# A change to a kernel

A Trainium2 kernel in raw Bass. Each change is traced through the code before it is run; then its result is given, and at the end why.

## The inputs

From the reference program:

~~~python
kernel_name = 'mk_cond_resid_d4_seqx_r8_717b29'
~~~

The reference program's inputs, by name, type and shape:

~~~text
x: float32 [32, 32, 512]
itok_B_0_15: int32 [32]
itok_B_0_2: int32 [32]
itok_B_3_7: int32 [32]
itok_Bx16_0_63: int32 [32, 16]
itok_B_207_1644: int32 [32]
L0_cond_weights: float32 [16, 32, 32]
L1_cond_W: float32 [512, 512]
L1_cond_lora_A: float32 [5, 512, 32]
L1_cond_lora_B_w: float32 [512, 32]
L2_cond_weight: float32 [8, 512, 512]
L3_cond_Wq: float32 [4096, 512]
L3_cond_Wk: float32 [1024, 512]
L3_cond_Wv: float32 [1024, 512]
L3_cond_Wo: float32 [512, 4096]
L3_cond_q_norm_w: float32 [128]
L3_cond_k_norm_w: float32 [128]
L3_cond_k_cache: float32 [64, 32, 8, 128]
L3_cond_v_cache: float32 [64, 32, 8, 128]
~~~

## The kernel

This version passes the check below. Parts that the changes do not touch are left out, as marked.

~~~python
from contextlib import ExitStack
import concourse.bass as bass
import numpy as np
from concourse import mybir
F32 = mybir.dt.float32
F32R = mybir.dt.float32r
I32 = mybir.dt.int32
ALU = mybir.AluOpType
ACT = mybir.ActivationFunctionType
AX_X = mybir.AxisListType.X
P = 128
BANK = 512
B, S, H = 32, 32, 512
TOK = B * S
TT = TOK // P
BT = P // S
KC = H // P
NS0 = 16
NL, R = 5, 32
LR = NL * R
NE = 8
D, HQ, HK = 128, 32, 8
REP = HQ // HK
QW = REP * D
WE = QW + 2 * D
QK = QW + D
PAGES, PS, NPP = 64, 32, 16
L = NPP * PS
KEYS = L + S
NCH = L // P
PPT = P // PS
ST = REP * S + S
THETA, EPS = 10000.0, 1e-6
SCALE = float(1.0 / np.sqrt(D))
HALF = D // 2
MASKED = 1e30
MAGIC = 1.5 * 2.0**23
TWO_PI_HI = 6.28125
TWO_PI_LO = float(2.0 * np.pi - TWO_PI_HI)
PI_IN = float(np.nextafter(np.float32(np.pi), np.float32(0.0)))
def f32(ap):
    return ap.bitcast(F32)
class Bench:
    def __init__(self, nc, ctx, prefix):
        self.nc, self.ctx, self.prefix = nc, ctx, prefix
    def sb(self, name, shape, dt=F32):
        return self.ctx.enter_context(self.nc.sbuf_tensor(f"{self.prefix}_{name}", shape, dt))
    def psum(self, name, shape):
        return self.ctx.enter_context(self.nc.psum_tensor(f"{self.prefix}_{name}", shape, F32))
    def sem(self, name):
        return self.ctx.enter_context(self.nc.semaphore(f"{self.prefix}_{name}"))
def three_pass(pe, out, w_hi, w_lo, x_hi, x_lo, first, last):
    pe.matmul(out, w_lo, x_hi, start=first, stop=False)
    pe.matmul(out, w_hi, x_lo, start=False, stop=False)
    return pe.matmul(out, w_hi, x_hi, start=False, stop=last)
def stage_rope(nc, inp, tabs):
    with ExitStack() as ctx:
        m = Bench(nc, ctx, "rope")
# ... lines 59 to 79 left out
            def _(sp):
                sp.dma_start(inv[:], inp["rope_inv_freq"].partition_broadcast(P)).then_inc(landed, 16)
                sp.dma_start(w[:, 0, :], inp["L3_cond_q_norm_w"].partition_broadcast(P)).then_inc(landed, 16)
                sp.dma_start(w[:, 1, :], inp["L3_cond_k_norm_w"].partition_broadcast(P)).then_inc(landed, 16)
                sp.dma_start(len_i[:], inp["itok_B_207_1644"].partition_broadcast(P)).then_inc(landed, 16)
            @block.gpsimd
            def _(pool):
                nc.gpsimd.iota(pos_i[:], pattern=[[0, 1]], base=0, channel_multiplier=1).then_inc(iota_done, 1)
# ... lines 88 to 127 left out
            def _(act):
                act.wait_ge(angle, 1)
                nc.scalar.activation(sin[:], red[:], ACT.Sin).then_inc(trig, 1)
                act.wait_ge(angle, 2)
                nc.scalar.activation(cos[:], red[:], ACT.Sin).then_inc(trig, 1)
def stage_layers(nc, inp, ident, xT_hi, xT_lo, x3_d):
    with ExitStack() as ctx:
# ... lines 135 to 154 left out
        XM = BT * (P + S)
        x2m = m.sb("x2m", [P, 2, KC, XM])
        ps = [m.psum(f"ps{i}", [P, BANK]) for i in range(8)]
# ... lines 158 to 204 left out
            def _(sp):
                sp.dma_start(idx[:, 0, :], inp["itok_B_0_15"].rearrange("(a b) -> a b", a=1)).then_inc(idx_in, 16)
                sp.dma_start(idx[:, 1, :], inp["itok_B_3_7"].rearrange("(a b) -> a b", a=1)).then_inc(idx_in, 16)
                sp.dma_start(x[:], inp["x"].rearrange("(t b) c h -> (b c) t h", b=BT)).then_inc(x_in, 16)
                sp.dma_start(w1n[:], inp["L1_cond_W"].rearrange("(o p) i -> p o i", p=P)).then_inc(w1_in, 16)
                for l in range(NL):
                    sp.dma_start(a_n[:, :, l * R:(l + 1) * R],
                                 inp["L1_cond_lora_A"][l].rearrange("(k p) r -> p k r", p=P)).then_inc(small_in, 16)
                sp.dma_start(bw_n[:], inp["L1_cond_lora_B_w"].rearrange("(o p) r -> p o r", p=P)).then_inc(small_in, 16)
                sp.dma_start(lab_i[:], inp["itok_B_0_2"].partition_broadcast(P)).then_inc(small_in, 16)
                for e in range(NE):
                    if e >= 2:
                        sp.wait_ge(written, pos_of[("W2T", (e - 2) * KC + KC - 1)] + 1)
                    sp.dma_start(w2n[:, e % 2], inp["L2_cond_weight"][e].rearrange("(o p) i -> p o i", p=P)).then_inc(w2_in[e % 2], 16)
                for t in range(TT):
                    sp.wait_ge(x_new, 2 * TT + t + 1)
                    sp.dma_start(x3_d[t], x[:, t, :]).then_inc(x3_out, 16)
                sp.wait_ge(x3_out, 16 * TT)
            @block.gpsimd
            def _(pool):
                nc.gpsimd.memset(w0[:], 0.0).then_inc(w0_zero, 1)
                nc.gpsimd.memset(ident[:], 0.0).then_inc(ident_made, 1)
                pool.wait_ge(ident_made, 1)
                nc.gpsimd.affine_select(out=ident[:], in_=ident[:], compare_op=ALU.not_equal, fill=1.0, base=0,
                                        pattern=[[-1, P]], channel_multiplier=1).then_inc(ident_made, 1)
                nc.gpsimd.memset(x2m[:], 0.0).then_inc(x2m_zero, 1)
                nc.gpsimd.iota(lab_of[:], pattern=[[1, NL], [0, R]], base=0, channel_multiplier=0,
                               allow_small_or_imprecise_dtypes=True).then_inc(x2m_zero, 1)
# ... lines 233 to 306 left out
            def _(act):
                act.wait_ge(idx_in, 32)
                act.wait_ge(w0_zero, 1)
                for b in range(B):
                    s = act.value_load(idx[0:1, 0, b:b + 1], min_val=0, max_val=NS0 - 1)
                    t, r = b // BT, slice((b % BT) * S, (b % BT + 1) * S)
                    act.dma_start(w0[r, t, r], inp["L0_cond_weights"][bass.ds(s, 1)].rearrange("a c d -> (a c) d")).then_inc(w0_in, 16)
                for i, u in enumerate(uses):
                    bank, kind, j = ps[i % 8], *u
                    if u in split_no:
                        act.wait_ge(written, i + 1)
                        if kind == "W1T":
                            dst = w1_hi[:, j, :]
                            src = bank[:]
                        else:
                            if kind == "x3T" and j == 0:
                                act.wait_ge(x_new, 2 * TT)
                            dst = xT_hi[:, :, j * P:(j + 1) * P]
                            src = bank[:].rearrange("p (k t) -> p k t", k=KC)
                        act.activation(dst, src, ACT.Copy).then_inc(split_hi, 1)
                    elif kind == "BwT":
                        act.wait_ge(written, i + 1)
                        rows = P if j == 0 else R
                        act.activation(bw_t[0:rows, j, :], bank[0:rows, :], ACT.Copy).then_inc(bw_ready, 1)
                    elif kind == "W2T" and j % 2 == 0:
                        act.wait_ge(written, i + 1)
                        act.activation(w2t[:, j // KC, j % KC, :], bank[:], ACT.Copy).then_inc(w2_act, 1)
# ... lines 334 to 382 left out
                            dst = x2m[:, j % 2, k, :].rearrange("p (b c) -> p b c", c=P + S)[:, :, 0:S]
                            t = v.tensor_copy(dst, bank[:, k * P:(k + 1) * P].rearrange("p (b c) -> p b c", c=S))
                        t.then_inc(x2m_ready, 1)
def stage_project(nc, inp, ident, xT_hi, xT_lo, tabs, qk_d, v_d, kt_d):
    N = HK * TT
    with ExitStack() as ctx:
        m = Bench(nc, ctx, "prj")
# ... lines 390 to 403 left out
        qst = [m.sb(f"qst{i}", [P, BT, ST]) for i in range(2)]
        vst = [m.sb(f"vst{i}", [P, D]) for i in range(4)]
        ps = [m.psum(f"ps{i}", [P, 2 * BANK]) for i in range(2)]
# ... lines 407 to 423 left out
        q_staged = m.sem("q_staged")
        stage_free = m.sem("stage_free")
        kst_free = m.sem("kst_free")
        stored = m.sem("stored")
# ... lines 428 to 431 left out
        WJ = KC + 2
        UNROLL = 2 * TT
        def job_of(c, g, last_head):
            return WJ + c * (WJ + 2) + g - (WJ if last_head else 0)
        def loop(eng, body):
            last = HK // 2 - 1
            with eng.Fori(0, last) as it:
                for j in range(UNROLL):
                    body(it, j, False)
            for j in range(UNROLL):
                body(last, j, True)
        with nc.Block() as block:
            @block.sync
            def _(sp):
# ... lines 446 to 459 left out
                def body(it, j, tail):
                    n, c, t, slot = it * UNROLL + j, it * 2 + j // TT, j % TT, j // TT
                    if t == 0 and not tail:
                        sp.wait_ge(job_t, job_of(c, 0, False))
                        load_w(c + 2, slot)
                    sp.wait_ge(q_staged, n + 3)
                    dst = qk_d[t * BT:(t + 1) * BT, bass.ds(c, 1)].rearrange("b a d x -> d (b a) x")
                    sp.dma_start(dst, qst[j % 2][:]).then_inc(stored, 16)
                    sp.wait_ge(v_staged, n + 1)
                    sp.dma_start(v_d[t, :, bass.ds(c * D, D)], vst[j % 4][:]).then_inc(stored, 16)
                    sp.wait_ge(stored, (n + 1) * 32)
                    sp.sem_inc(stage_free, 1)
                    if t >= TT - 2:
                        u = t % 2
                        k = c * 2 + u
                        last_head = tail and slot == 1
                        sp.wait_ge(job_act, job_of(c, WJ + u, last_head) + 1)
                        sp.wait_ge(job_dve, job_of(c, WJ + u, last_head) + 1)
                        dst = kt_d[bass.ds(k * PPT, PPT)].rearrange("g d x -> d g x")
                        sp.dma_start(dst, kst[u][:].rearrange("p g h t -> p g (h t)")).then_inc(k_stored, 16)
                        if not last_head:
                            load_k(k + 2, u)
                        sp.wait_ge(k_stored, (k + 1) * 16)
                        sp.sem_inc(kst_free, 1)
# ... lines 484 to 512 left out
                def body(it, j, tail):
                    n, c, t, slot = it * UNROLL + j, it * 2 + j // TT, j % TT, j // TT
                    last_head = tail and slot == 1
                    if t >= WJ or not last_head:
                        pe.wait_ge(job_dve, job_of(c, t, last_head))
                        pe.wait_ge(job_act, job_of(c, t, last_head))
                        if t == 0:
                            pe.wait_ge(w_in[1 - slot], (it + 1 + slot) * 48)
                        if t < WJ:
                            weight_job(t, 1 - slot)
                        else:
                            pe.wait_ge(kn_in[t % 2], (c + 1) * 16)
                            cache_job(t % 2)
                    if not (tail and j >= UNROLL - 2):
                        pe.wait_ge(roped, n + 1)
                        pe.wait_ge(v_staged, n + 1)
                        multiply(j + 2)
                    pe.wait_ge(normed, n + 1)
                    pe.wait_ge(q_staged, n + 2)
                    for h in range(REP + 1):
                        o = pt[:, h * P:(h + 1) * P]
                        last = pe.transpose(o, qn[j % 2][:, h * P:(h + 1) * P], ident[:])
                    last.then_inc(turned, 1)
# ... lines 536 to 546 left out
            def _(act):
                act.sem_inc(q_staged, 2)
                for g in range(WJ):
                    hi, _, bank = split_of(g, 0)
                    act.wait_ge(job_t, g + 1)
                    act.activation(hi, bank, ACT.Copy).then_inc(job_act, 1)
                def squares(j, n):
                    act.wait_ge(mm_done, n + 1)
                    if not isinstance(n, int) or n >= 2:
                        act.wait_ge(reduced, n - 1)
                    act.activation(sq[j % 2][:, 0:QW], ps[j % 2][:, 0:QW], ACT.Square).then_inc(q_squared, 1)
                    act.wait_ge(k_roped, n + 1)
                    act.activation(sq[j % 2][:, QW:QK], ps[j % 2][:, QW:QK], ACT.Square).then_inc(squared, 1)
                    if not isinstance(n, int) or n >= 4:
                        act.wait_ge(stage_free, n - 1)
                    act.activation(vst[j % 4][:], ps[j % 2][:, QK:WE], ACT.Copy).then_inc(v_staged, 1)
                squares(0, 0)
                squares(1, 1)
                def body(it, j, tail):
                    n, c, t, slot = it * UNROLL + j, it * 2 + j // TT, j % TT, j // TT
                    last_head = tail and slot == 1
                    if t >= WJ or not last_head:
                        act.wait_ge(job_t, job_of(c, t, last_head) + 1)
                        if t < WJ:
                            hi, _, bank = split_of(t, 1 - slot)
                            act.activation(hi, bank, ACT.Copy).then_inc(job_act, 1)
                        else:
                            act.wait_ge(kst_free, c * 2 + t % 2 + 1)
                            dst, bank = keys_of(0, t % 2)
                            act.activation(dst, bank, ACT.Copy).then_inc(job_act, 1)
                    if not (tail and j >= UNROLL - 2):
                        squares(j + 2, n + 2)
                    act.wait_ge(turned, n + 1)
                    act.wait_ge(stage_free, n + 1)
                    q_src = pt[:, 0:QW].rearrange("p (h b t) -> p b h t", h=REP, b=BT)
                    k_src = pt[:, QW:QK].rearrange("p (b t) -> p b t", b=BT)
                    act.activation(qst[j % 2][:, :, 0:REP * S].rearrange("p b (h t) -> p b h t", h=REP), q_src, ACT.Copy)
                    act.activation(qst[j % 2][:, :, REP * S:ST], k_src, ACT.Copy).then_inc(q_staged, 1)
                loop(act, body)
            @block.vector
            def _(dve):
# ... lines 588 to 592 left out
                def rope(j, n):
# ... lines 594 to 607 left out
                    v.tensor_tensor(b[:, :, lo], q[:, :, hi], sn_q[:, t:t + 1, lo].broadcast_to([P, REP, HALF]), ALU.mult)
                    v.tensor_tensor(b[:, :, hi], q[:, :, lo], sn_q[:, t:t + 1, hi].broadcast_to([P, REP, HALF]), ALU.mult).then_inc(roped, 1)
                    dve.wait_ge(squared, n + 1)
                    v.tensor_reduce(ss[s][:], sq[s][:].rearrange("p (h d) -> p h d", h=REP + 1), AX_X, ALU.add).then_inc(reduced, 1)
                rope(0, 0)
                rope(1, 1)
                def body(it, j, tail):
                    n, c, t, slot = it * UNROLL + j, it * 2 + j // TT, j % TT, j // TT
                    last_head = tail and slot == 1
                    if t >= WJ or not last_head:
                        if t < WJ:
                            hi, lo, bank = split_of(t, 1 - slot)
                            dve.wait_ge(job_act, job_of(c, t, last_head) + 1)
                            v.tensor_tensor(lo, bank, f32(hi), ALU.subtract).then_inc(job_dve, 1)
                        else:
                            dve.wait_ge(job_t, job_of(c, t, last_head) + 1)
                            dve.wait_ge(kst_free, c * 2 + t % 2 + 1)
                            dst, bank = keys_of(1, t % 2)
                            v.tensor_copy(dst, bank).then_inc(job_dve, 1)
                    if not (tail and j >= UNROLL - 2):
                        rope(j + 2, n + 2)
                loop(dve, body)
            @block.gpsimd
            def _(pool):
                g = nc.gpsimd
                g.memset(power[:], -0.5)
                g.memset(floor[:], D * EPS).then_inc(pool_step, 1)
                pool.wait_ge(pool_step, 1)
                def body(it, j, tail):
                    n, s = it * UNROLL + j, j % 2
                    pool.wait_ge(roped, n + 1)
                    g.tensor_tensor(ta[s][:], ta[s][:], tb[s][:], ALU.add).then_inc(pool_step, 1)
                    pool.wait_ge(reduced, n + 1)
                    pool.wait_ge(q_staged, n + 1)
                    g.tensor_tensor(rs[s][:], ss[s][:], floor[:], ALU.add).then_inc(pool_step, 1)
                    pool.wait_ge(pool_step, n * 3 + 3)
                    g.tensor_tensor(rstd[s][:], rs[s][:], power[:], ALU.pow).then_inc(pool_step, 1)
                    pool.wait_ge(pool_step, n * 3 + 4)
                    r = rstd[s][:].rearrange("p (h a) -> p h a", a=1).broadcast_to([P, REP + 1, D])
                    rows = lambda x: x[s][:].rearrange("p (h d) -> p h d", h=REP + 1)
                    g.tensor_tensor(rows(qn), rows(ta), r, ALU.mult).then_inc(normed, 1)
                loop(pool, body)
def stage_attend(nc, inp, ident, qk_d, v_d, kt_d, o_d):
    GROUP = 4
    UNROLL = 2 * HK
    N = B * HK
    AHEAD = 3
    with ExitStack() as ctx:
        m = Bench(nc, ctx, "att")
        kT = [m.sb(f"kT{i}", [P, NPP, HK, PS]) for i in range(2)]
        vc = [m.sb(f"vc{i}", [P, NCH, HK * D]) for i in range(2)]
        qk = [m.sb(f"qk{i}", [P, HK, ST]) for i in range(2)]
        vn = [m.sb(f"vn{i}", [S, HK * D]) for i in range(2)]
        table = m.sb("table", [1, B * NPP], I32)
        len_i = m.sb("len_i", [P, B], I32)
        lens = m.sb("lens", [P, B])
        key_no = m.sb("key_no", [P, KEYS])
        mask = [m.sb(f"mask{i}", [P, KEYS]) for i in range(2)]
        neg = [m.sb(f"neg{i}", [P, KEYS]) for i in range(2)]
        nmax = [m.sb(f"nmax{i}", [P, 1]) for i in range(2)]
        prob = [m.sb(f"prob{i}", [P, KEYS]) for i in range(2)]
        total = [m.sb(f"total{i}", [P, 1]) for i in range(2)]
        inv = [m.sb(f"inv{i}", [P, 1]) for i in range(2)]
        pT = m.sb("pT", [P, NCH + 1, P])
        ost = [m.sb(f"ost{i}", [P, HK, P]) for i in range(2)]
        ps = [m.psum(f"ps{i}", [P, 2 * BANK]) for i in range(2)]
        pa = m.psum("pa", [P, BANK])
        pb = m.psum("pb", [P, BANK])
        po = [m.psum(f"po{i}", [P, BANK]) for i in range(2)]
        NA = 2
# ... lines 678 to 680 left out
        kq_in = [m.sem(f"kq_in{i}") for i in range(2)]
        v_in = [m.sem(f"v_in{i}") for i in range(2)]
        numbered = m.sem("numbered")
        masked = m.sem("masked")
        scored = m.sem("scored")
        maxed = m.sem("maxed")
        exped = m.sem("exped")
        inverted = m.sem("inverted")
# ... lines 689 to 693 left out
        o_staged = m.sem("o_staged")
        o_stored = m.sem("o_stored")
        ost_free = m.sem("ost_free")
        v_pages = inp["L3_cond_v_cache"].rearrange("g s h d -> g s (h d)")
        with nc.Block() as block:
            @block.sync
            def _(sp):
                sp.dma_start(table[:], inp["itok_Bx16_0_63"].rearrange("(a b) j -> a (b j)", a=1)).then_inc(table_in, 16)
                sp.dma_start(len_i[:], inp["itok_B_207_1644"].partition_broadcast(P)).then_inc(lens_in, 16)
                sp.wait_ge(table_in, 16)
                sp.sem_inc(ost_free, 2)
                def load(b, slot):
                    sp.dma_start(qk[slot][:], qk_d[bass.ds(b, 1)].rearrange("a h d x -> d (a h) x")).then_inc(kq_in[slot], 16)
                    for j in range(NPP):
                        g = sp.value_load(table[0:1, bass.ds(b * NPP + j, 1)], min_val=0, max_val=PAGES - 1)
                        sp.dma_start(kT[slot][:, j].rearrange("p h t -> p (h t)"),
                                     kt_d[bass.ds(g, 1)].rearrange("a d x -> (a d) x")).then_inc(kq_in[slot], 16)
                load(0, 0)
                load(1, 1)
                def body(it, tail):
                    for slot in range(2):
                        b = it * 2 + slot
                        if not tail:
                            sp.wait_ge(scored, b * HK + HK)
                            load(b + 2, slot)
                        sp.wait_ge(o_staged, (b + 1) * (HK // GROUP) + 2)
                        sp.dma_start(o_d[bass.ds(b, 1)].rearrange("a d x -> (a d) x"),
                                     ost[slot][:].rearrange("p h x -> p (h x)")).then_inc(o_stored, 16)
                        sp.wait_ge(o_stored, (b + 1) * 16)
                        sp.sem_inc(ost_free, 1)
                with sp.Fori(0, B // 2 - 1) as it:
                    body(it, False)
                body(B // 2 - 1, True)
            @block.gpsimd
            def _(pool):
                g = nc.gpsimd
                g.iota(key_no[:, 0:L], pattern=[[1, L]], base=0, channel_multiplier=0,
                       allow_small_or_imprecise_dtypes=True).then_inc(numbered, 1)
                g.memset(key_no[:, L:KEYS], -1.0).then_inc(numbered, 1)
                pool.wait_ge(table_in, 16)
                def load(b, slot):
                    pool.dma_start(vn[slot][:], v_d[bass.ds(b, 1)].rearrange("a s c -> (a s) c")).then_inc(v_in[slot], 16)
                    for j in range(NPP):
                        page = pool.value_load(table[0:1, bass.ds(b * NPP + j, 1)], min_val=0, max_val=PAGES - 1)
                        r = slice(j % PPT * PS, (j % PPT + 1) * PS)
                        pool.dma_start(vc[slot][r, j // PPT, :], v_pages[bass.ds(page, 1)].rearrange("a s c -> (a s) c")).then_inc(v_in[slot], 16)
                load(0, 0)
                load(1, 1)
                with pool.Fori(0, B // 2 - 1) as it:
                    for slot in range(2):
                        b = it * 2 + slot
                        pool.wait_ge(valued, b * HK + HK)
                        load(b + 2, slot)
            @block.tensor
            def _(pe):
                def scores(j, it=None):
                    s, h = j // HK % 2, j % HK
                    q = qk[s][:, h, 0:P]
                    pe.matmul(ps[j % 2][:, 0:L], q, kT[s][:, :, h, :], start=True, stop=True)
                    pe.matmul(ps[j % 2][:, L:KEYS], q, qk[s][:, h, P:ST], start=True, stop=True).then_inc(scored, 1)
                def turn(j):
                    p = prob[j % 2]
                    for c in range(NCH):
                        o = pa[:, c * P:(c + 1) * P] if c < NA else pb[:, (c - NA) * P:(c - NA + 1) * P]
                        pe.transpose(o, p[:, c * P:(c + 1) * P], ident[:])
                    pe.transpose(pb[0:S, (NCH - NA) * P:(NCH - NA + 1) * P], p[:, L:KEYS], ident[:]).then_inc(turned, 1)
                def values(j):
                    s, h = j // HK % 2, j % HK
                    cols = slice(h * D, (h + 1) * D)
                    o = po[j // GROUP % 2][:, j % GROUP * P:(j % GROUP + 1) * P]
                    for c in range(NCH):
                        pe.matmul(o, vc[s][:, c, cols], pT[:, c, :], start=(c == 0), stop=False)
                    pe.matmul(o, vn[s][:, cols], pT[0:S, NCH, :], start=False, stop=True).then_inc(valued, 1)
                pe.wait_ge(kq_in[0], 16 * (NPP + 1))
                scores(0)
                scores(1)
                pe.wait_ge(normed, 1)
                turn(0)
                pe.wait_ge(maxed, 1)
                scores(2)
                def body(it, j, tail):
                    n = it * UNROLL + j
                    b = it * 2 + j // HK
                    pe.wait_ge(out_a, n + 1)
                    pe.wait_ge(out_b, n + 1)
                    if j % GROUP == 0:
                        pe.wait_ge(o_staged, it * (UNROLL // GROUP) + j // GROUP + 1)
                    if j % HK == 0:
                        pe.wait_ge(v_in[j // HK], (it + 1) * 16 * (NPP + 1))
                    values(j)
                    if not (tail and j + 1 >= UNROLL):
                        pe.wait_ge(normed, n + 2)
                        turn(j + 1)
                    if not (tail and j + AHEAD >= UNROLL):
                        pe.wait_ge(maxed, n + 2)
                        if (j + AHEAD) % HK == 0:
                            pe.wait_ge(kq_in[(j + AHEAD) // HK % 2], (it + (j + AHEAD) // UNROLL + 1) * 16 * (NPP + 1))
                        scores(j + AHEAD)
                with pe.Fori(0, B // 2 - 1) as it:
                    for j in range(UNROLL):
                        body(it, j, False)
                for j in range(UNROLL):
                    body(B // 2 - 1, j, True)
            @block.vector
            def _(dve):
                v = nc.vector
                dve.wait_ge(lens_in, 16)
                v.tensor_copy(lens[:], len_i[:]).then_inc(lens_ready, 1)
                def smallest(j):
                    v.tensor_tensor_reduce(neg[j % 2][:], mask[j // HK % 2][:], ps[j % 2][:, 0:KEYS], 1.0, 3.0e38,
                                           ALU.add, ALU.min, nmax[j % 2][:]).then_inc(maxed, 1)
                def make_mask(b, slot):
                    v.tensor_scalar(mask[slot][:], key_no[:], lens[:, bass.ds(b, 1)], MASKED, ALU.is_ge, ALU.mult).then_inc(masked, 1)
                def normalize(j, n, more, b=None, slot=None):
                    if more:
                        dve.wait_ge(scored, n + 2)
                        if b is not None:
                            dve.wait_ge(maxed, n + 1)
                            make_mask(b, slot)
                            dve.wait_ge(masked, b + 1)
                    dve.wait_ge(exped, n + 1)
                    v.reciprocal(inv[j % 2][:], total[j % 2][:]).then_inc(inverted, 1)
                    if more:
                        smallest(j + 1)
                    dve.wait_ge(inverted, n + 1)
                    v.tensor_scalar(prob[j % 2][:], prob[j % 2][:], inv[j % 2][:, 0:1], None, ALU.mult).then_inc(normed, 1)
                dve.wait_ge(numbered, 2)
                dve.wait_ge(lens_ready, 1)
                make_mask(0, 0)
                dve.wait_ge(masked, 1)
                dve.wait_ge(scored, 1)
                smallest(0)
                normalize(0, 0, True)
                def body(it, j, tail):
                    n = it * UNROLL + j
                    dve.wait_ge(turned, n + 1)
                    v.tensor_copy(pT[:, 0:NA, :], pa[:, 0:NA * P].rearrange("p (c q) -> p c q", c=NA)).then_inc(out_a, 1)
                    if not (tail and j + 1 >= UNROLL):
                        more = not (tail and j + 2 >= UNROLL)
                        if more and (j + 2) % HK == 0:
                            normalize(j + 1, n + 1, True, it * 2 + (j + 2) // HK, (j + 2) // HK % 2)
                        else:
                            normalize(j + 1, n + 1, more)
                with dve.Fori(0, B // 2 - 1) as it:
                    for j in range(UNROLL):
                        body(it, j, False)
                for j in range(UNROLL):
                    body(B // 2 - 1, j, True)
            @block.scalar
            def _(act):
                act.sem_inc(o_staged, 2)
                def exps(j, n):
                    act.wait_ge(maxed, n + 1)
                    act.activation(prob[j % 2][:], neg[j % 2][:], ACT.Exp, bias=nmax[j % 2][:, 0:1], scale=-1.0,
                                   accum_out=total[j % 2][:]).then_inc(exped, 1)
                exps(0, 0)
                exps(1, 1)
                def body(it, j, tail):
                    n = it * UNROLL + j
                    act.wait_ge(turned, n + 1)
                    act.activation(pT[:, NA:NCH, :], pb[:, 0:(NCH - NA) * P].rearrange("p (c q) -> p c q", q=P), ACT.Copy)
                    act.activation(pT[0:S, NCH, :], pb[0:S, (NCH - NA) * P:(NCH - NA + 1) * P], ACT.Copy).then_inc(out_b, 1)
                    if not (tail and j + 2 >= UNROLL):
                        exps(j + 2, n + 2)
                    if j % GROUP == GROUP - 1:
                        g = j // GROUP
                        act.wait_ge(valued, n + 1)
                        if g % 2 == 0:
                            act.wait_ge(ost_free, it * 2 + j // HK + 1)
                        act.activation(ost[j // HK][:, g % 2 * GROUP:(g % 2 + 1) * GROUP, :],
                                       po[g % 2][:].rearrange("p (h q) -> p h q", h=GROUP), ACT.Copy).then_inc(o_staged, 1)
                with act.Fori(0, B // 2 - 1) as it:
                    for j in range(UNROLL):
                        body(it, j, False)
                for j in range(UNROLL):
                    body(B // 2 - 1, j, True)
def stage_output(nc, inp, ident, o_d, x3_d, out_d):
    CH = HQ * D // P
    Q = 4
    CQ = CH // Q
    UNROLL = 2 * Q
    SL = 8
    CS = CH // SL
    with ExitStack() as ctx:
# ... lines 878 to 887 left out
        py = [m.psum(f"py{i}", [P, BANK]) for i in range(2)]
# ... lines 889 to 898 left out
        stored = [m.sem(f"stored{i}") for i in range(2)]
        with nc.Block() as block:
            @block.sync
            def _(sp):
                def load_w(s):
                    src = inp["L3_cond_Wo"][:, s * CS * P:(s + 1) * CS * P].rearrange("(o p) e -> p o e", p=P)
                    sp.dma_start(wn[s % 2][:], src).then_inc(w_in[s % 2], 16)
                def load_o(it, i):
                    t, q, s = it * 2 + i // Q, i % Q, i % 2
                    src = o_d[bass.ds(t * BT, BT), :, q * CQ * S:(q + 1) * CQ * S].rearrange("b d x -> d b x")
                    sp.dma_start(o_n[s][:], src).then_inc(o_in[s], 16)
                    if q == 0:
                        x = x3_d[bass.ds(t, 1)].rearrange("a p h -> (a p) h")
                        sp.dma_start(x3[i // Q % 2][:], x).then_inc(x3_in[i // Q % 2], 16)
                for s in range(SL):
                    if s >= 2:
                        sp.wait_ge(w_turned, (s - 1) * CS)
                    load_w(s)
                load_o(0, 0)
                load_o(0, 1)
                def store(t, s):
                    sp.wait_ge(summed, t + 1)
                    sp.dma_start(out_d[bass.ds(t, 1)].rearrange("a p h -> (a p) h"), y[s][:]).then_inc(stored[s], 16)
                def body(it, i, first, tail):
                    u = it * UNROLL + i
                    if not (tail and i + 2 >= UNROLL):
                        sp.wait_ge(o_lo_done, u + 1)
                        if (i + 2) % Q == 0 and not (first and i + 2 == Q):
                            sp.wait_ge(summed, it * 2 + (i + 2) // Q - 1)
                        load_o(it, i + 2)
                    if i % Q == 1 and not (first and i == 1):
                        store(it * 2 + i // Q - 1, (i // Q + 1) % 2)
                for i in range(UNROLL):
                    body(0, i, True, False)
                with sp.Fori(1, TT // 2 - 1) as it:
                    for i in range(UNROLL):
                        body(it, i, False, False)
                for i in range(UNROLL):
                    body(TT // 2 - 1, i, False, True)
                store(TT - 1, (TT - 1) % 2)
                for s in range(2):
                    sp.wait_ge(stored[s], 16 * (TT // 2))
            @block.tensor
            def _(pe):
                for c in range(CH):
                    s = c // CS
                    if c % CS == 0:
                        pe.wait_ge(w_in[s % 2], 16 * (s // 2 + 1))
                    if c >= 4:
                        pe.wait_ge(w_lo, c - 3)
                    for o in range(KC):
                        t = pe.transpose(pw[c % 4][:, o * P:(o + 1) * P], wn[s % 2][:, o, c % CS * P:(c % CS + 1) * P], ident[:])
                    t.then_inc(w_turned, 1)
                pe.wait_ge(w_lo, CH)
                def body(it, i, tail):
                    u, q = it * UNROLL + i, i % Q
                    pe.wait_ge(o_lo_done, u + 1)
                    if q == 0 and not (isinstance(it, int) and it == 0):
                        pe.wait_ge(summed, it * 2 + i // Q - 1)
                    for c in range(CQ):
                        w = q * CQ + c
                        last = three_pass(pe, py[i // Q][:], o_hi[i % 2][:, c, :], o_lo[i % 2][:, c, :], wt_hi[:, w, :],
                                          wt_lo[:, w, :], w == 0, w == CH - 1)
                    last.then_inc(unit_done, 1)
                for i in range(UNROLL):
                    body(0, i, False)
                with pe.Fori(1, TT // 2) as it:
                    for i in range(UNROLL):
                        body(it, i, False)
            @block.scalar
            def _(act):
                for c in range(CH):
                    act.wait_ge(w_turned, c + 1)
                    act.activation(wt_hi[:, c, :], pw[c % 4][:], ACT.Copy).then_inc(w_hi, 1)
                def body(it, i):
                    u = it * UNROLL + i
                    act.wait_ge(o_in[i % 2], (it * (UNROLL // 2) + i // 2 + 1) * 16)
                    if not isinstance(u, int) or u >= 2:
                        act.wait_ge(unit_done, u - 1)
                    src = o_n[i % 2][:].rearrange("p b (c t) -> p c b t", c=CQ)
                    dst = o_hi[i % 2][:].rearrange("p c (b t) -> p c b t", b=BT)
                    act.activation(dst, src, ACT.Copy).then_inc(o_hi_done, 1)
                for i in range(UNROLL):
                    body(0, i)
                with act.Fori(1, TT // 2) as it:
                    for i in range(UNROLL):
                        body(it, i)
            @block.vector
            def _(dve):
                v = nc.vector
                for c in range(CH):
                    dve.wait_ge(w_hi, c + 1)
                    v.tensor_tensor(wt_lo[:, c, :], pw[c % 4][:], f32(wt_hi[:, c, :]), ALU.subtract).then_inc(w_lo, 1)
                def add(t, s, round_of, first):
                    dve.wait_ge(unit_done, t * Q + Q)
                    dve.wait_ge(x3_in[s], (round_of + 1) * 16)
                    if not first:
                        dve.wait_ge(stored[s], round_of * 16)
                    v.tensor_tensor(y[s][:], x3[s][:], py[s][:], ALU.add).then_inc(summed, 1)
                def body(it, i, peeled):
                    u = it * UNROLL + i
                    dve.wait_ge(o_hi_done, u + 1)
                    src = o_n[i % 2][:].rearrange("p b (c t) -> p c b t", c=CQ)
                    dst = o_lo[i % 2][:].rearrange("p c (b t) -> p c b t", b=BT)
                    hi = f32(o_hi[i % 2][:]).rearrange("p c (b t) -> p c b t", b=BT)
                    v.tensor_tensor(dst, src, hi, ALU.subtract).then_inc(o_lo_done, 1)
                    if i == 1 and not peeled:
                        add(it * 2 - 1, 1, it - 1, isinstance(it, int))
                    if i == Q + 1:
                        add(it * 2, 0, it, peeled)
                for i in range(UNROLL):
                    body(0, i, True)
                for i in range(UNROLL):
                    body(1, i, False)
                with dve.Fori(2, TT // 2) as it:
                    for i in range(UNROLL):
                        body(it, i, False)
                add(TT - 1, 1, TT // 2 - 1, False)
def program(nc, inp, out):
    x3_d = nc.dram_tensor("x3_scratch", [TT, P, H], F32).ap()
    qk_d = nc.dram_tensor("qk_scratch", [B, HK, D, ST], F32).ap()
    v_d = nc.dram_tensor("v_scratch", [TT, P, HK * D], F32).ap()
    kt_d = nc.dram_tensor("kt_scratch", [PAGES, D, HK * PS], F32).ap()
    o_d = nc.dram_tensor("o_scratch", [B, D, HK * P], F32).ap()
    with ExitStack() as ctx:
        ident = ctx.enter_context(nc.sbuf_tensor("ident", [P, P], F32))
        with ExitStack() as early:
            xT_hi = early.enter_context(nc.sbuf_tensor("xT_hi", [P, KC, TOK], F32R))
            xT_lo = early.enter_context(nc.sbuf_tensor("xT_lo", [P, KC, TOK], F32R))
            stage_layers(nc, inp, ident, xT_hi, xT_lo, x3_d)
            tabs = [early.enter_context(nc.sbuf_tensor(f"tab{i}", [P, TT, D], F32)) for i in range(4)]
            stage_rope(nc, inp, tabs)
            stage_project(nc, inp, ident, xT_hi, xT_lo, tabs, qk_d, v_d, kt_d)
        v_rows = v_d.rearrange("t (b s) c -> (t b) s c", s=S)
        stage_attend(nc, inp, ident, qk_d, v_rows, kt_d, o_d)
        stage_output(nc, inp, ident, o_d, x3_d, out.rearrange("(t b) s h -> t (b s) h", b=BT))
INPUTS = ["x", "itok_B_0_15", "itok_B_0_2", "itok_B_3_7", "itok_Bx16_0_63", "itok_B_207_1644", "L0_cond_weights",
          "L1_cond_W", "L1_cond_lora_A", "L1_cond_lora_B_w", "L2_cond_weight", "L3_cond_Wq", "L3_cond_Wk", "L3_cond_Wv",
          "L3_cond_Wo", "L3_cond_q_norm_w", "L3_cond_k_norm_w", "L3_cond_k_cache", "L3_cond_v_cache"]
def inverse_frequencies():
    return (np.float32(1.0) / np.power(np.float32(THETA), np.arange(0, D, 2, dtype=np.float32) / np.float32(D))).astype(np.float32)
def kernel(**inputs):
# ... lines 1041 to 1044 left out
    for name in INPUTS + ["rope_inv_freq"]:
        a = inverse_frequencies() if name == "rope_inv_freq" else np.ascontiguousarray(inputs[name])
        arrays[f"in_{name}"] = a
        args[name] = nc.dram_tensor(f"in_{name}", a.shape, mybir.dt.from_np(a.dtype), kind="ExternalInput").ap()
    out = nc.dram_tensor("out", [B, S, H], F32, kind="ExternalOutput").ap()
# ... lines 1050 to 1052 left out
~~~

## The check

Each version is built for the chip and then run in the instruction-level simulator with its race detector on. The run must end, and the outputs must be finite and agree with the reference within bounds. A version can fail by a data race, a semaphore race, a deadlock, NaN or inf, wrong values, a read of memory that it has not written, or a refusal by the build. The simulator fills memory that was never written with NaN and refuses most reads of bytes that still belong to an earlier tile.

## Change 1, to the kernel above

~~~diff
--- before.py
+++ after.py
@@ -29,7 +29,8 @@
 KEYS = L + S
 NCH = L // P
 PPT = P // PS
-ST = REP * S + S
+QS = REP * S
+ST = QS + S
 THETA, EPS = 10000.0, 1e-6
 SCALE = float(1.0 / np.sqrt(D))
 HALF = D // 2
@@ -383,7 +384,7 @@
                             dst = x2m[:, j % 2, k, :].rearrange("p (b c) -> p b c", c=P + S)[:, :, 0:S]
                             t = v.tensor_copy(dst, bank[:, k * P:(k + 1) * P].rearrange("p (b c) -> p b c", c=S))
                         t.then_inc(x2m_ready, 1)
-def stage_project(nc, inp, ident, xT_hi, xT_lo, tabs, qk_d, v_d, kt_d):
+def stage_project(nc, inp, ident, xT_hi, xT_lo, tabs, q_d, k_d, v_d, kt_d):
     N = HK * TT
     with ExitStack() as ctx:
         m = Bench(nc, ctx, "prj")
@@ -463,11 +464,14 @@
                         sp.wait_ge(job_t, job_of(c, 0, False))
                         load_w(c + 2, slot)
                     sp.wait_ge(q_staged, n + 3)
-                    dst = qk_d[t * BT:(t + 1) * BT, bass.ds(c, 1)].rearrange("b a d x -> d (b a) x")
-                    sp.dma_start(dst, qst[j % 2][:]).then_inc(stored, 16)
+                    tile = slice(t * BT, (t + 1) * BT)
+                    sp.dma_start(q_d[tile, bass.ds(c, 1)].rearrange("b a d x -> d (b a) x"),
+                                 qst[j % 2][:, :, 0:QS]).then_inc(stored, 16)
+                    sp.dma_start(k_d[tile, :, bass.ds(c * S, S)].rearrange("b d x -> d b x"),
+                                 qst[j % 2][:, :, QS:ST]).then_inc(stored, 16)
                     sp.wait_ge(v_staged, n + 1)
                     sp.dma_start(v_d[t, :, bass.ds(c * D, D)], vst[j % 4][:]).then_inc(stored, 16)
-                    sp.wait_ge(stored, (n + 1) * 32)
+                    sp.wait_ge(stored, (n + 1) * 48)
                     sp.sem_inc(stage_free, 1)
                     if t >= TT - 2:
                         u = t % 2
@@ -580,8 +584,8 @@
                     act.wait_ge(stage_free, n + 1)
                     q_src = pt[:, 0:QW].rearrange("p (h b t) -> p b h t", h=REP, b=BT)
                     k_src = pt[:, QW:QK].rearrange("p (b t) -> p b t", b=BT)
-                    act.activation(qst[j % 2][:, :, 0:REP * S].rearrange("p b (h t) -> p b h t", h=REP), q_src, ACT.Copy)
-                    act.activation(qst[j % 2][:, :, REP * S:ST], k_src, ACT.Copy).then_inc(q_staged, 1)
+                    act.activation(qst[j % 2][:, :, 0:QS].rearrange("p b (h t) -> p b h t", h=REP), q_src, ACT.Copy)
+                    act.activation(qst[j % 2][:, :, QS:ST], k_src, ACT.Copy).then_inc(q_staged, 1)
                 loop(act, body)
             @block.vector
             def _(dve):
@@ -647,30 +651,34 @@
                     rows = lambda x: x[s][:].rearrange("p (h d) -> p h d", h=REP + 1)
                     g.tensor_tensor(rows(qn), rows(ta), r, ALU.mult).then_inc(normed, 1)
                 loop(pool, body)
-def stage_attend(nc, inp, ident, qk_d, v_d, kt_d, o_d):
+def stage_attend(nc, inp, ident, q_d, k_d, v_d, kt_d, o_d):
     GROUP = 4
     UNROLL = 2 * HK
     N = B * HK
     AHEAD = 3
     with ExitStack() as ctx:
         m = Bench(nc, ctx, "att")
-        kT = [m.sb(f"kT{i}", [P, NPP, HK, PS]) for i in range(2)]
+        PG = NPP + 1
+        PA = (PG + 1) // 2
+        KA, KB = PA * PS, (PG - PA) * PS
+        PAD = 2 * KA
+        kT = [m.sb(f"kT{i}", [P, PG, HK, PS]) for i in range(2)]
         vc = [m.sb(f"vc{i}", [P, NCH, HK * D]) for i in range(2)]
-        qk = [m.sb(f"qk{i}", [P, HK, ST]) for i in range(2)]
+        q = [m.sb(f"q{i}", [P, HK, QS]) for i in range(2)]
         vn = [m.sb(f"vn{i}", [S, HK * D]) for i in range(2)]
         table = m.sb("table", [1, B * NPP], I32)
         len_i = m.sb("len_i", [P, B], I32)
         lens = m.sb("lens", [P, B])
-        key_no = m.sb("key_no", [P, KEYS])
-        mask = [m.sb(f"mask{i}", [P, KEYS]) for i in range(2)]
-        neg = [m.sb(f"neg{i}", [P, KEYS]) for i in range(2)]
+        key_no = m.sb("key_no", [P, PAD])
+        mask = [m.sb(f"mask{i}", [P, PAD]) for i in range(2)]
+        neg = [m.sb(f"neg{i}", [P, PAD]) for i in range(2)]
         nmax = [m.sb(f"nmax{i}", [P, 1]) for i in range(2)]
         prob = [m.sb(f"prob{i}", [P, KEYS]) for i in range(2)]
         total = [m.sb(f"total{i}", [P, 1]) for i in range(2)]
         inv = [m.sb(f"inv{i}", [P, 1]) for i in range(2)]
         pT = m.sb("pT", [P, NCH + 1, P])
         ost = [m.sb(f"ost{i}", [P, HK, P]) for i in range(2)]
-        ps = [m.psum(f"ps{i}", [P, 2 * BANK]) for i in range(2)]
+        ps = [m.psum(f"ps{i}", [P, 2, BANK]) for i in range(2)]
         pa = m.psum("pa", [P, BANK])
         pb = m.psum("pb", [P, BANK])
         po = [m.psum(f"po{i}", [P, BANK]) for i in range(2)]
@@ -681,7 +689,9 @@
         kq_in = [m.sem(f"kq_in{i}") for i in range(2)]
         v_in = [m.sem(f"v_in{i}") for i in range(2)]
         numbered = m.sem("numbered")
+        padded = m.sem("padded")
         masked = m.sem("masked")
+        may_reduce = m.sem("may_reduce")
         scored = m.sem("scored")
         maxed = m.sem("maxed")
         exped = m.sem("exped")
@@ -694,6 +704,9 @@
         o_staged = m.sem("o_staged")
         o_stored = m.sem("o_stored")
         ost_free = m.sem("ost_free")
+        def pages_of(b, engine):
+            return nc.values_load_multi_w_load_instructions(table[0:1, bass.ds(b * NPP, NPP)], engines=[engine],
+                                                            min_val=0, max_val=PAGES - 1)[1]
         v_pages = inp["L3_cond_v_cache"].rearrange("g s h d -> g s (h d)")
         with nc.Block() as block:
             @block.sync
@@ -703,9 +716,10 @@
                 sp.wait_ge(table_in, 16)
                 sp.sem_inc(ost_free, 2)
                 def load(b, slot):
-                    sp.dma_start(qk[slot][:], qk_d[bass.ds(b, 1)].rearrange("a h d x -> d (a h) x")).then_inc(kq_in[slot], 16)
-                    for j in range(NPP):
-                        g = sp.value_load(table[0:1, bass.ds(b * NPP + j, 1)], min_val=0, max_val=PAGES - 1)
+                    sp.dma_start(q[slot][:], q_d[bass.ds(b, 1)].rearrange("a h d x -> d (a h) x")).then_inc(kq_in[slot], 16)
+                    sp.dma_start(kT[slot][:, NPP].rearrange("p h t -> p (h t)"),
+                                 k_d[bass.ds(b, 1)].rearrange("a d x -> (a d) x")).then_inc(kq_in[slot], 16)
+                    for j, g in enumerate(pages_of(b, mybir.EngineType.SP)):
                         sp.dma_start(kT[slot][:, j].rearrange("p h t -> p (h t)"),
                                      kt_d[bass.ds(g, 1)].rearrange("a d x -> (a d) x")).then_inc(kq_in[slot], 16)
                 load(0, 0)
@@ -730,11 +744,11 @@
                 g.iota(key_no[:, 0:L], pattern=[[1, L]], base=0, channel_multiplier=0,
                        allow_small_or_imprecise_dtypes=True).then_inc(numbered, 1)
                 g.memset(key_no[:, L:KEYS], -1.0).then_inc(numbered, 1)
+                g.memset(key_no[:, KEYS:PAD], MASKED).then_inc(numbered, 1)
                 pool.wait_ge(table_in, 16)
                 def load(b, slot):
                     pool.dma_start(vn[slot][:], v_d[bass.ds(b, 1)].rearrange("a s c -> (a s) c")).then_inc(v_in[slot], 16)
-                    for j in range(NPP):
-                        page = pool.value_load(table[0:1, bass.ds(b * NPP + j, 1)], min_val=0, max_val=PAGES - 1)
+                    for j, page in enumerate(pages_of(b, mybir.EngineType.Pool)):
                         r = slice(j % PPT * PS, (j % PPT + 1) * PS)
                         pool.dma_start(vc[slot][r, j // PPT, :], v_pages[bass.ds(page, 1)].rearrange("a s c -> (a s) c")).then_inc(v_in[slot], 16)
                 load(0, 0)
@@ -748,9 +762,8 @@
             def _(pe):
                 def scores(j, it=None):
                     s, h = j // HK % 2, j % HK
-                    q = qk[s][:, h, 0:P]
-                    pe.matmul(ps[j % 2][:, 0:L], q, kT[s][:, :, h, :], start=True, stop=True)
-                    pe.matmul(ps[j % 2][:, L:KEYS], q, qk[s][:, h, P:ST], start=True, stop=True).then_inc(scored, 1)
+                    pe.matmul(ps[j % 2][:, 0, 0:KA], q[s][:, h, :], kT[s][:, 0:PA, h, :], start=True, stop=True)
+                    pe.matmul(ps[j % 2][:, 1, 0:KB], q[s][:, h, :], kT[s][:, PA:PG, h, :], start=True, stop=True).then_inc(scored, 1)
                 def turn(j):
                     p = prob[j % 2]
                     for c in range(NCH):
@@ -764,7 +777,7 @@
                     for c in range(NCH):
                         pe.matmul(o, vc[s][:, c, cols], pT[:, c, :], start=(c == 0), stop=False)
                     pe.matmul(o, vn[s][:, cols], pT[0:S, NCH, :], start=False, stop=True).then_inc(valued, 1)
-                pe.wait_ge(kq_in[0], 16 * (NPP + 1))
+                pe.wait_ge(kq_in[0], 16 * (PG + 1))
                 scores(0)
                 scores(1)
                 pe.wait_ge(normed, 1)
@@ -779,7 +792,7 @@
                     if j % GROUP == 0:
                         pe.wait_ge(o_staged, it * (UNROLL // GROUP) + j // GROUP + 1)
                     if j % HK == 0:
-                        pe.wait_ge(v_in[j // HK], (it + 1) * 16 * (NPP + 1))
+                        pe.wait_ge(v_in[j // HK], (it + 1) * 16 * PG)
                     values(j)
                     if not (tail and j + 1 >= UNROLL):
                         pe.wait_ge(normed, n + 2)
@@ -787,7 +800,7 @@
                     if not (tail and j + AHEAD >= UNROLL):
                         pe.wait_ge(maxed, n + 2)
                         if (j + AHEAD) % HK == 0:
-                            pe.wait_ge(kq_in[(j + AHEAD) // HK % 2], (it + (j + AHEAD) // UNROLL + 1) * 16 * (NPP + 1))
+                            pe.wait_ge(kq_in[(j + AHEAD) // HK % 2], (it + (j + AHEAD) // UNROLL + 1) * 16 * (PG + 1))
                         scores(j + AHEAD)
                 with pe.Fori(0, B // 2 - 1) as it:
                     for j in range(UNROLL):
@@ -800,40 +813,43 @@
                 dve.wait_ge(lens_in, 16)
                 v.tensor_copy(lens[:], len_i[:]).then_inc(lens_ready, 1)
                 def smallest(j):
-                    v.tensor_tensor_reduce(neg[j % 2][:], mask[j // HK % 2][:], ps[j % 2][:, 0:KEYS], 1.0, 3.0e38,
+                    halves = [a.rearrange("p (a k) -> p a k", a=2) for a in (neg[j % 2][:], mask[j // HK % 2][:])]
+                    v.tensor_tensor_reduce(halves[0], halves[1], ps[j % 2][:, :, 0:KA], 1.0, 3.0e38,
                                            ALU.add, ALU.min, nmax[j % 2][:]).then_inc(maxed, 1)
                 def make_mask(b, slot):
                     v.tensor_scalar(mask[slot][:], key_no[:], lens[:, bass.ds(b, 1)], MASKED, ALU.is_ge, ALU.mult).then_inc(masked, 1)
-                def normalize(j, n, more, b=None, slot=None):
-                    if more:
-                        dve.wait_ge(scored, n + 2)
-                        if b is not None:
-                            dve.wait_ge(maxed, n + 1)
-                            make_mask(b, slot)
-                            dve.wait_ge(masked, b + 1)
+                def minimum(j, n, b):
+                    dve.wait_ge(scored, n + 1)
+                    if j % HK == 0:
+                        dve.wait_ge(masked, b + 1)
+                    dve.sem_inc(may_reduce, 1)
+                    smallest(j)
+                def normalize(j, n):
                     dve.wait_ge(exped, n + 1)
                     v.reciprocal(inv[j % 2][:], total[j % 2][:]).then_inc(inverted, 1)
-                    if more:
-                        smallest(j + 1)
                     dve.wait_ge(inverted, n + 1)
                     v.tensor_scalar(prob[j % 2][:], prob[j % 2][:], inv[j % 2][:, 0:1], None, ALU.mult).then_inc(normed, 1)
-                dve.wait_ge(numbered, 2)
+                for i in range(2):
+                    v.memset(ps[i][:, 1, KB:KA], 0.0).then_inc(padded, 1)
+                dve.wait_ge(padded, 2)
+                dve.wait_ge(numbered, 3)
                 dve.wait_ge(lens_ready, 1)
                 make_mask(0, 0)
-                dve.wait_ge(masked, 1)
-                dve.wait_ge(scored, 1)
-                smallest(0)
-                normalize(0, 0, True)
+                make_mask(1, 1)
+                minimum(0, 0, 0)
+                minimum(1, 1, 0)
+                normalize(0, 0)
                 def body(it, j, tail):
                     n = it * UNROLL + j
                     dve.wait_ge(turned, n + 1)
                     v.tensor_copy(pT[:, 0:NA, :], pa[:, 0:NA * P].rearrange("p (c q) -> p c q", c=NA)).then_inc(out_a, 1)
                     if not (tail and j + 1 >= UNROLL):
-                        more = not (tail and j + 2 >= UNROLL)
-                        if more and (j + 2) % HK == 0:
-                            normalize(j + 1, n + 1, True, it * 2 + (j + 2) // HK, (j + 2) // HK % 2)
-                        else:
-                            normalize(j + 1, n + 1, more)
+                        normalize(j + 1, n + 1)
+                    if not (tail and j + 2 >= UNROLL):
+                        minimum(j + 2, n + 2, it * 2 + (j + 2) // HK)
+                    if not tail and j % HK == HK - 2:
+                        dve.wait_ge(maxed, n + 2)
+                        make_mask(it * 2 + 2 + j // HK, j // HK)
                 with dve.Fori(0, B // 2 - 1) as it:
                     for j in range(UNROLL):
                         body(it, j, False)
@@ -844,7 +860,7 @@
                 act.sem_inc(o_staged, 2)
                 def exps(j, n):
                     act.wait_ge(maxed, n + 1)
-                    act.activation(prob[j % 2][:], neg[j % 2][:], ACT.Exp, bias=nmax[j % 2][:, 0:1], scale=-1.0,
+                    act.activation(prob[j % 2][:], neg[j % 2][:, 0:KEYS], ACT.Exp, bias=nmax[j % 2][:, 0:1], scale=-1.0,
                                    accum_out=total[j % 2][:]).then_inc(exped, 1)
                 exps(0, 0)
                 exps(1, 1)
@@ -1016,7 +1032,8 @@
                 add(TT - 1, 1, TT // 2 - 1, False)
 def program(nc, inp, out):
     x3_d = nc.dram_tensor("x3_scratch", [TT, P, H], F32).ap()
-    qk_d = nc.dram_tensor("qk_scratch", [B, HK, D, ST], F32).ap()
+    q_d = nc.dram_tensor("q_scratch", [B, HK, D, QS], F32).ap()
+    k_d = nc.dram_tensor("k_scratch", [B, D, HK * S], F32).ap()
     v_d = nc.dram_tensor("v_scratch", [TT, P, HK * D], F32).ap()
     kt_d = nc.dram_tensor("kt_scratch", [PAGES, D, HK * PS], F32).ap()
     o_d = nc.dram_tensor("o_scratch", [B, D, HK * P], F32).ap()
@@ -1028,9 +1045,9 @@
             stage_layers(nc, inp, ident, xT_hi, xT_lo, x3_d)
             tabs = [early.enter_context(nc.sbuf_tensor(f"tab{i}", [P, TT, D], F32)) for i in range(4)]
             stage_rope(nc, inp, tabs)
-            stage_project(nc, inp, ident, xT_hi, xT_lo, tabs, qk_d, v_d, kt_d)
+            stage_project(nc, inp, ident, xT_hi, xT_lo, tabs, q_d, k_d, v_d, kt_d)
         v_rows = v_d.rearrange("t (b s) c -> (t b) s c", s=S)
-        stage_attend(nc, inp, ident, qk_d, v_rows, kt_d, o_d)
+        stage_attend(nc, inp, ident, q_d, k_d, v_rows, kt_d, o_d)
         stage_output(nc, inp, ident, o_d, x3_d, out.rearrange("(t b) s h -> t (b s) h", b=BT))
 INPUTS = ["x", "itok_B_0_15", "itok_B_0_2", "itok_B_3_7", "itok_Bx16_0_63", "itok_B_207_1644", "L0_cond_weights",
           "L1_cond_W", "L1_cond_lora_A", "L1_cond_lora_B_w", "L2_cond_weight", "L3_cond_Wq", "L3_cond_Wk", "L3_cond_Wv",
~~~

### Trace

1. The diff, hunk by hunk.
- `QS = 128`, `ST = 160`, values as before.
- `stage_project` takes `q_d`, `k_d`; the `qst` store becomes two DMAs; the `stored` wait goes to 48 per trip; ACT slices are renamed.
- `stage_attend`: `PG = 17`, `PA = 9`, `KA = 288`, `KB = 256`, `PAD = 576`; `kT` gains a page; `qk` becomes `q`; `key_no`, `mask`, `neg` widen to 576; `ps` becomes `[P, 2, BANK]`.
- New semaphores `padded`, `may_reduce`; new helper `pages_of`.
- SP `load`: one more DMA on `kq_in`.
- Pool: a third `numbered` write; `pages_of`.
- PE: new `scores`, new `kq_in` counts, the `v_in` count written with `PG`.
- DVE: `smallest` on halves, new `minimum`, shorter `normalize`, PSUM memsets, new body order, masks made earlier.
- ACT: Exp reads `neg[:, 0:KEYS]`.
- `program`: two DRAM scratch tensors.

2. Projection stores. Each trip issues three DMAs on `stored`, 48 in all, so the wait `(n + 1) * 48` is 48 at n=0 and 3072 at n=63. SP issues nothing more on `stored` until that wait passes, so only the full count meets it. The `k_d` slice is `[4, 128, 32]`, rearranged to `d b x`, matching `qst[:, :, 128:160]`. With c = 0..7 and t = 0..7, all of `q_d` and `k_d` is written. Column `c*S + s` matches `kT[slot][:, NPP]` read as `(h t)`.

3. Load counts. SP `load` issues 1 + 1 + 16 = 18 DMAs, 288 per load, and `16 * (PG + 1)` = 288. At it=0, j=5 PE waits for `kq_in[1]` at 288; at j=13 for `kq_in[0]` at 576, the load of b=2. Pool issues 17 DMAs, 272, equal to `16 * PG`. SP's reloads still sit behind `scored >= b*HK + HK`. The body of `values_load_multi_w_load_instructions` is not printed, so no finding rests on it; both callers stand behind `table_in`.

4. Score layout. The first matmul writes 288 columns of one bank, the second 256 columns of the next. Flat index a*288 + k gives cached keys 0..287, cached keys 288..511 at k = 0..223, the new keys at 512..543 and the pad at 544..575. `key_no` holds the iota on 0:512, -1 on 512:544 and `MASKED` on 544:576, counted by `numbered` = 3. The pad mask is 1e30 and the pad score is the memset 0.0, so the minimum is unaffected. The Trainium skill, "PSUM — Partial Sum Buffer", says a first matmul clears status bits, not data, so the zeros stay readable. The reduce has one PSUM input, and the memset writes fp32. PSUM use is 4 + 2 + 2 = 8 banks. SBUF grows by about 2 KiB for `kT` and shrinks by 2 KiB for `q`.

5. Does the PSUM memset meet the first matmuls? DVE runs `v.memset(ps[i][:, 1, KB:KA], 0.0).then_inc(padded, 1)` after `dve.wait_ge(lens_in, 16)` and the `lens` copy. PE begins with `pe.wait_ge(kq_in[0], 16 * (PG + 1))`, `scores(0)`, `scores(1)`, which write `ps[0][:, 1, 0:KB]` and `ps[1][:, 1, 0:KB]`. These are the same banks and all four quadrants; the columns are disjoint. The only wait on `padded` is `dve.wait_ge(padded, 2)`. `kq_in[0]` is raised by DMAs that SP issues after `table_in`, which carries nothing from DVE. No semaphore orders the memsets and the matmuls. The same skill page warns that two engines on one bank and quadrant collide even at disjoint columns. In time the memsets probably finish early, since PE needs 18 DMAs, but timing is not an order. This pair is unordered on every schedule.

6. The removed block in `normalize`. It held `scored >= n + 2`, `maxed >= n + 1` before `make_mask`, `masked >= b + 1`, and `smallest(j + 1)` after `exped >= n + 1`. The `scored` wait returns in `minimum` as n'+1. The mask waits are taken in step 8.

7. Who frees `neg` and `nmax` for `minimum(j + 2)`? Trip n first runs `normalize(j + 1, n + 1)`, which waits `exped >= n + 2`, so exps(n) and exps(n+1) are complete. `smallest(n + 2)` overwrites slot n%2, last read by exps(n). At n=0: `exped >= 2`, then `neg[0]` is rewritten. At n=253 `exped >= 255` precedes `minimum` 255 in slot 1. In the prologue, `minimum(0)` and `minimum(1)` write fresh slots. PE's `scores(n + 3)` waits `maxed >= n + 2`, which is `smallest(n + 1)`, the last reader of that `ps` slot. `prob[n%2]` is rewritten by exps(n+2) after `turned >= n + 1`, which follows `normed >= n + 1`. All of these close.

8. Masks. At it=0, j=6: `minimum(8, 8, 1)` waits `masked >= 2`, met in the prologue. Then `dve.wait_ge(maxed, 8)` covers `smallest(0..7)`, the readers of `mask[0]`, and `make_mask(2, 0)` raises `masked` to 3. At j=14, `minimum(16, 16, 2)` waits for 3 and reads slot 0; `maxed >= 16` then frees `mask[1]` for b=3. At it=14 masks 30 and 31 are made, `masked` reaches 32, and the tail's j=6 waits for 32. The `lens` index stops at 31.

9. Can the new order lock? Prologue: PE scores 0 and 1; DVE `minimum` 0 and 1; ACT exps 0 and 1; DVE `normalize(0)`; PE `turn(0)`, `scores(2)`. Trip 0: DVE copies, `normalize(1)` needs `exped >= 2`, `minimum(2)` needs `scored >= 3`; both are available. ACT exps(2) waits `maxed >= 3`, from that `minimum(2)`. PE `values(0)`, `turn(1)` on `normed >= 2`, `scores(3)` on `maxed >= 2`. Trip 1 needs `scored >= 4`, issued directly after `turn(1)`. At n=3 ACT waits `maxed >= 6` in exps(5) before staging. `minimum(5)` needs `scores(5)` from PE trip 2, before PE's `o_staged` wait at j=4 for value 2, already given. At j=8 PE waits for 3, staged in ACT trip 3. The chain has no cycle.

10. `reciprocal` and its neighbours. `inv[j % 2]` is read after `inverted >= n + 1`. Its rewrite two units later follows `dve.wait_ge(turned, ...)`, which depends on the `normed` of that reader. `may_reduce` is incremented 256 times, and no printed line waits on it, so it orders nothing and no wait can be met wrongly.

11. Weighing. Counts, layout, masks and slot reuse close, and no deadlock appears. One fault remains: the DVE memsets into the second bank of `ps[0]` and `ps[1]` have no order against `scores(0)` and `scores(1)`. It lies at the start of `stage_attend`, after build and earlier stages that the printed lines leave sound. The bytes are disjoint, so the outcome depends on the check treating the bank as the unit, as the skill's rule does. The forecast is a data race, reported as a PSUM bank conflict.

Verdict before the run: it fails with a data race (chance of passing: 33 in 100).

### Result

The version failed with a data race.

~~~text
PsumBankConflict: PSUM bank conflict (core 0): PE WRITE(att_ps0) and the earlier DVE WRITE(att_ps0) both use PSUM bank 1, partitions 0-31, and nothing orders them: the earlier instruction is DVE instruction #737 and engine PE is only synchronized with DVE instructions through #735.
Prior Instruction I-9038 : DVE Memset out=[dt.float32@att_ps0_set+768:[[1024, 128], [1, 32]]] mode=Const constant=0  update:S[att_padded]++1
Current Instruction I-8443 :  PE Matmult out=[dt.float32@att_ps0_set+512:[[1024, 128], [1, 256]]] in=[dt.float32@att_kT0_set+2304:[[4352, 128], [256, 8], [1, 32]], dt.float32@att_q0_set:[[1024, 128], [1, 128]]] start_tensor_calc=True stop_tensor_calc=True tile_size=(128, 128) tile_position=(0, 0)  update:S[att_scored]++1
~~~

## Trying a fix

Step 5 found it: DVE's Memset (#737, `att_ps0_set+768`, 32 columns) and PE's Matmult (`+512`, 256 columns) share PSUM bank 1, with PE synchronized only through #735. PE must wait for both `padded` increments before its first score; `ps[1]` carries the same slip.

~~~diff
--- before.py
+++ after.py
@@ -778,4 +778,5 @@
                         pe.matmul(o, vc[s][:, c, cols], pT[:, c, :], start=(c == 0), stop=False)
                     pe.matmul(o, vn[s][:, cols], pT[0:S, NCH, :], start=False, stop=True).then_inc(valued, 1)
+                pe.wait_ge(padded, 2)
                 pe.wait_ge(kq_in[0], 16 * (PG + 1))
                 scores(0)
~~~

`padded` reaches 2 only after both memsets complete, and those need only `lens_in` and earlier DVE work, so the new wait closes the pair in each `ps` tile without a cycle. Later scores follow in PE order, and their waits on `maxed` protect the reads. The remaining risk is a fault hidden after the first score: a pad read beside cleared written-bits, or a race in the reordered DVE loop. Both recount as sound. Chance of passing: 87 in 100.

The patched version passed the check.

The pass confirms that waiting for `padded` on PE orders the pair; the patched version was not run on a chip. The patch cures the fault and keeps the whole change. It also orders `scores(0)` after the memset of `ps[1]`, an order that this score does not need. "PE must wait" is too strong: the same wait in SP before `load(0, 0)` would also order the pair, through `kq_in[0]`.

## Why change 1 failed

The deciding rule is in the message and in the Trainium skill, "PSUM — Partial Sum Buffer": two engines on one bank and quadrant must be kept apart by a semaphore, whatever the addresses. The kernel before the change had no DVE write into the `ps` of `stage_attend`.

By that page a chip is harmed when the two writes overlap in time: it raises `PSUM_COLLISION` and mostly drops the VectorE write, which would leave the pad columns without their zeros. Whether they overlap in this kernel was not run, and in the failing version no semaphore excludes it.

The trace in hindsight. Step 5 decided it. The doubt in step 11, whether the check takes the bank as its unit at disjoint columns, is settled by the message: it does. The `ps[1]` pair has the same fault, unreported. Step 3 left the unprinted `values_load_multi_w_load_instructions` open; the patched version keeps `pages_of` unchanged and passes, which settles it for the simulator only. Step 5's "probably finish early" was a timing guess, not run. The trace named no second fault, and the run of the patched version showed none.

To carry over. When a change adds a VectorE memset into spare columns of a PSUM bank that a matmul also writes, check that the memset is ordered against every matmul into the same bank and quadrant. Either the first matmul comes after the memset, for example by its own wait on the memset's semaphore or through another engine's, or the memset waits for the matmuls before it and holds back those after it. A wait on the memset's semaphore in the writing engine alone does not order the pair, and disjoint columns do not separate it.
